# A change to a kernel

A Trainium2 kernel in raw Bass for eight cores. Each change is traced through the code before it is run; then its result is given, and at the end why.

## The inputs

From the reference program:

~~~python
kernel_name = 'mk_seq_preln_d1_jaxref_1024_432f44'
def setup_inputs(seed: int = 0):
    np.random.seed(seed)
    _w = jnp.asarray
    def _L0_attn_setup():
        import jax, jax.numpy as jnp
        import numpy as np
        B, T, D = (4, 4096, 1024)
        def _rmsnorm(y, w):
            return y * jax.lax.rsqrt(jnp.mean(y * y, axis=-1, keepdims=True) + 1e-06) * w
        key = jax.random.key(seed)
        ks = jax.random.split(key, 6)
        std = np.sqrt(2.0 / D).astype(np.float32)
        return {'x': jax.random.normal(ks[0], (B, T, D), dtype=jnp.float32), 'Wr': jax.random.normal(ks[1], (D, D), dtype=jnp.float32) * std, 'Wk': jax.random.normal(ks[2], (D, D), dtype=jnp.float32) * std, 'Wv': jax.random.normal(ks[3], (D, D), dtype=jnp.float32) * std, 'Wo': jax.random.normal(ks[4], (D, D), dtype=jnp.float32) * std, 'decay': jnp.ones((D,), dtype=jnp.float32) * 0.99, 'ln_w': jnp.ones((D,), dtype=jnp.float32)}
    _L0_attn_in = _L0_attn_setup()
    def _L0_ffn_setup():
        import jax, jax.numpy as jnp
        import numpy as np
        ALPHA = 1.0
        key = jax.random.key(seed)
        ks = jax.random.split(key, 7)
        B, S, IN, OUT = (8, 8192, 1024, 1024)
        RANK, DDIM, UDIM = (4, 100, 50)
        return {'hidden_states': jax.random.normal(ks[0], (B, S, IN), dtype=jnp.float32), 'W': jax.random.normal(ks[1], (OUT, IN), dtype=jnp.float32) * 0.02, 'b': jax.random.normal(ks[2], (OUT,), dtype=jnp.float32) * 0.02, 'lora_down': jax.random.normal(ks[3], (RANK, DDIM), dtype=jnp.float32) * 0.1, 'lora_up': jax.random.normal(ks[4], (UDIM, RANK), dtype=jnp.float32) * 0.1, 'down_aux': jax.random.normal(ks[5], (DDIM, IN), dtype=jnp.float32) * 0.03, 'up_aux': jax.random.normal(ks[6], (OUT, UDIM), dtype=jnp.float32) * 0.03}
    _L0_ffn_in = _L0_ffn_setup()
    _d = {
        "L0_attn_x": _L0_attn_in["x"],
        "L0_attn_Wr": _L0_attn_in["Wr"],
        "L0_attn_Wk": _L0_attn_in["Wk"],
        "L0_attn_Wv": _L0_attn_in["Wv"],
        "L0_attn_Wo": _L0_attn_in["Wo"],
        "L0_attn_decay": _L0_attn_in["decay"],
        "L0_attn_ln_w": _L0_attn_in["ln_w"],
        "L0_ffn_W": _L0_ffn_in["W"],
        "L0_ffn_b": _L0_ffn_in["b"],
        "L0_ffn_lora_down": _L0_ffn_in["lora_down"],
        "L0_ffn_lora_up": _L0_ffn_in["lora_up"],
        "L0_ffn_down_aux": _L0_ffn_in["down_aux"],
        "L0_ffn_up_aux": _L0_ffn_in["up_aux"],
    }
    _x0 = _d["L0_attn_x"]
    _d["L0_attn_x"] = jax.random.normal(jax.random.fold_in(jax.random.key(seed), 1), (4, 4096, 1024), dtype=_x0.dtype)
    del _x0
    return _d
~~~

## The kernel

This version passes the check below. Parts that the changes do not touch are left out, as marked.

~~~python
import numpy as np
import contextlib
import ml_dtypes
import concourse.bass as bass
import concourse.mybir as mybir
from concourse.bass_utils import run_bass_kernel_spmd
F32 = mybir.dt.float32
BF16 = mybir.dt.bfloat16
AF = mybir.ActivationFunctionType
ALU = mybir.AluOpType
B, T, D = 4, 4096, 1024
HALF = 2048
LN_CAP = 23.025850929940457
NP, NO, NG = 16, 32, 16
def build_nc():
    nc = bass.Bass("TRN2", target_bir_lowering=False)
    def dram(name, shape, kind="ExternalInput"):
        return nc.dram_tensor(name, shape, F32, kind=kind).ap()
    x_own = dram("x_own", [HALF, D])
    x_pre = dram("x_pre", [HALF, D])
    Wk_h = dram("WkT", [8, 128, D])
    Wv_h = dram("WvT", [8, 128, D])
# ... lines 23 to 31 left out
    id_h = nc.dram_tensor("ident", [128, 128], BF16, kind="ExternalInput").ap()
    out_h = dram("out", [HALF, D], kind="ExternalOutput")
    with contextlib.ExitStack() as stk:
        def sb(name, shape, dtype):
            return stk.enter_context(nc.sbuf_tensor(name, shape, dtype))
        def sem(name):
            return stk.enter_context(nc.semaphore(name))
        WK = sb("WK", [128, 8192], BF16)
        WV = sb("WV", [128, 8192], BF16)
        WR = sb("WR", [128, 8192], BF16)
        WO = sb("WO", [128, 8192], BF16)
        WF = sb("WF", [128, 8192], BF16)
# ... lines 44 to 47 left out
        XT = [sb(f"XT{k}", [128, D], F32) for k in range(3)]
        X1 = [sb(f"X1_{k}", [128, D], F32) for k in range(3)]
        XR = [sb(f"XR{k}", [128, D], F32) for k in range(2)]
        ET = [sb(f"ET{k}", [128, 1024], F32) for k in range(2)]
        KP = sb("KP", [128, 1024], F32)
        STA = [sb(f"STA{k}", [128, 512], F32) for k in range(2)]
        TH = [sb(f"TH{k}", [128, 512], F32) for k in range(2)]
        iota = sb("iota", [128, 1024], F32)
        bb = sb("bb", [128, D], F32)
        ident = sb("ident_t", [128, 128], BF16)
        junk = sb("junk", [128, 128], F32)
        warm = sb("warm", [128, 512], BF16)
        cst = sb("cst_t", [128, 24], F32)
        e8 = sb("e8", [128, 8], F32)
# ... lines 62 to 81 left out
        PS = stk.enter_context(nc.psum_tensor("PS", [128, 8 * 512], F32))
# ... lines 83 to 86 left out
        d_cst = sem("d_cst")
        d_x = [sem(f"d_x{k}") for k in range(8)]
        d_wk = [sem(f"d_wk{k}") for k in range(8)]
        d_wv = [sem(f"d_wv{k}") for k in range(8)]
        d_wr = [sem(f"d_wr{k}") for k in range(8)]
        d_wf = [sem(f"d_wf{k}") for k in range(2)]
        d_wo = [sem(f"d_wo{k}") for k in range(2)]
        d_lora = sem("d_lora")
        d_bb = sem("d_bb")
        d_id = sem("d_id")
        d_xr = [sem(f"d_xr{k}") for k in range(4)]
        d_st = [sem(f"d_st{k}") for k in range(5)]
        p_k, p_v, p_r = sem("p_k"), sem("p_v"), sem("p_r")
        p_s, p_o, p_f, p_m = sem("p_s"), sem("p_o"), sem("p_f"), sem("p_m")
        p_t, p_t2 = sem("p_t"), sem("p_t2")
        v_pro = sem("v_pro")
        v_kc = sem("v_kc")
        v_bn, v_mv, v_ve = sem("v_bn"), sem("v_mv"), sem("v_ve")
        v_bn2, v_mv2, v_ve2 = sem("v_bn2"), sem("v_mv2"), sem("v_ve2")
        v_sq = sem("v_sq")
        v_uk, v_uv = sem("v_uk"), sem("v_uv")
        v_car = sem("v_car")
        v_st, v_cc, v_y = sem("v_st"), sem("v_cc"), sem("v_y")
        v_ss, v_x1, v_oa, v_out = sem("v_ss"), sem("v_x1"), sem("v_oa"), sem("v_out")
        v_m = sem("v_m")
        a_pro = sem("a_pro")
        a_e, a_th = sem("a_e"), sem("a_th")
        a_ap, a_ev = sem("a_ap"), sem("a_ev")
        a_ap2, a_ev2 = sem("a_ap2"), sem("a_ev2")
        g_init = sem("g_init")
        g_wo = sem("g_wo")
        g_rs, g_nb, g_rs2, g_nb2 = sem("g_rs"), sem("g_nb"), sem("g_rs2"), sem("g_nb2")
        g_inv = sem("g_inv")
        g_out = sem("g_out")
        block = stk.enter_context(nc.Block())
        def bank(k, n=1):
            return PS[:, k * 512:(k + n) * 512]
        def lnT_chunk(c):
            q, r = (c // 4) % 4, c % 4
            v = lnT[:, q * 4096:(q + 1) * 4096].rearrange("p (k t) -> p k t", k=8)
            return v[:, :, r * 128:(r + 1) * 128]
        def ln2T_chunk(g):
            s = g % 2
            return ln2T[:, s * 1024:(s + 1) * 1024].rearrange("p (k t) -> p k t", k=8)
        def y_tile(b, m):
            o = (b % 2) * 4096 + m * 512
            return yT[:, o:o + 512]
        def y_chunk(g, m):
            o = ((g // 4) % 2) * 4096 + m * 512 + (g % 4) * 128
            return yT[:, o:o + 128]
        def x_tile(c):
            if c < 8:
                return (XT + X1 + XR)[c]
            return XT[(c - 8) % 3]
        def x_sem(c):
            if c < 8:
                return d_x[c], 16
            return d_x[(c - 8) % 3], 16 * ((c - 8) // 3 + 2)
        def lnc_of(c):
            return lnc[c % 4] if c < 24 else lnc[c % 2]
        def turn_bank(c):
            k = (1, 5, 3, 7)[c % 4] if c < 8 else 6 + c % 2 if c < 23 else 1
            return bank(k).bitcast(BF16)
        def turns_of(n):
            return {3: (8, 9), 4: (10,), 5: (11,), 6: (12,), 7: (13, 14), 8: (15,),
                    }.get(n, (7 + n,) if n > 8 else ())
        def own_chunk(i):
            if i == 0:
                return 23
            return 24 + i // 2 if i < 16 and i % 2 == 1 else None
        def e_own(i):
            s = i % 4
            return ET[s // 2][:, (s % 2) * 512:(s % 2 + 1) * 512]
        def kp_own(i):
            return KP[:, (i % 2) * 512:(i % 2 + 1) * 512]
        def o_bank(g):
            return 6 if g in (13, 15) else 2
        def f_bank(g):
            return {13: 2, 15: 6}.get(g, 4)
        def turn2_bank(g):
            return bank(5 if g < 12 else 1).bitcast(BF16)
        def sq_place(g):
            return bank(4 if g <= 12 else 0)[:, 0:128]
        def x1_of(g):
            return {14: XT[2], 15: KP}.get(g, X1[g % 3])
        def xr_of(g):
            return XT[g - 14] if g >= 14 else XR[g % 2]
        def xr_sem(g):
            return (d_xr[g - 12], 16) if g >= 14 else (d_xr[g % 2], 16 * (g // 2 + 1))
        def st_sem(g):
            return d_st[g - 11] if g >= 14 else d_st[g % 3]
        wf_stage = (X1[0], X1[1])
        wo_stage = (X1[2], XR[1])
        def sync_program(e):
            def x_load(c):
                src = x_pre if c < 16 else x_own
                r = c % 16
                e.dma_start(out=x_tile(c)[:], in_=src[r * 128:(r + 1) * 128, :]
                            ).then_inc(x_sem(c)[0], 16)
            def x_next(c):
                e.wait_ge(a_ap, c - 3 if c < 11 else c - 2)
                x_load(c)
            def residual(g):
                if g == 1:
                    e.wait_ge(g_wo, 8)
                elif 2 <= g < 14:
                    e.wait_ge(v_x1, g - 1)
                elif g >= 14:
                    e.wait_ge(a_ap, 32)
                e.dma_start(out=xr_of(g)[:], in_=x_own[g * 128:(g + 1) * 128, :]
                            ).then_inc(xr_sem(g)[0], 16)
            def store(g):
                if g < 11:
                    e.wait_ge(g_out, g + 1)
                else:
                    e.wait_ge(v_out, g - 10)
                e.dma_start(out=out_h[g * 128:(g + 1) * 128, :], in_=x1_of(g)[:]
                            ).then_inc(st_sem(g), 16)
            e.dma_start(out=cst[:], in_=cst_h).then_inc(d_cst, 16)
            x_load(0)
            e.dma_start(out=ident[:], in_=id_h).then_inc(d_id, 16)
            x_load(2)
            e.wait_ge(d_x[0], 16)
            x_load(4)
            e.wait_ge(d_x[2], 16)
            x_load(6)
            for c in range(8, 28):
                x_next(c)
            residual(0)
            x_next(28)
            residual(1)
            for c in range(29, 32):
                x_next(c)
            for g in range(12):
                residual(g + 2)
                if g >= 1:
                    store(g - 1)
                if g in (6, 7):
                    residual(g + 8)
            for g in range(11, 15):
                store(g)
            for j in range(2):
                cols = slice(j * 512, (j + 1) * 512)
                e.wait_ge(v_out, 5 + j)
                e.dma_start(out=out_h[15 * 128:16 * 128, cols], in_=x1_of(15)[:, cols]
                            ).then_inc(st_sem(15), 16)
            e.wait_ge(d_st[0], 16 * 5)
            e.wait_ge(d_st[1], 16 * 5)
            e.wait_ge(d_st[2], 16 * 4)
            e.wait_ge(d_st[3], 16)
            e.wait_ge(d_st[4], 32)
        def tensor_program(e):
            def block_ready(q):
                e.wait_ge(a_ev, 4 * q + 4)
            def turn(c):
                e.wait_ge(a_ap, c + 1)
                if c == 0:
                    e.wait_ge(d_id, 16)
                if 4 <= c < 8:
                    e.wait_ge(a_ev, c - 3)
                elif 8 <= c < 23:
                    e.wait_ge(v_uv, 2)
                    e.wait_ge(a_ev, c - 1)
                elif c == 23:
                    e.wait_ge(v_uk, 16)
                else:
                    e.wait_ge(a_ev, c)
                for k in range(8):
                    ins = e.transpose(turn_bank(c)[:, k * 128:(k + 1) * 128],
                                      lnc_of(c)[:, k * 128:(k + 1) * 128], ident[:])
                ins.then_inc(p_t, 1)
            def turn_second(g):
                e.wait_ge(a_ap2, g + 1)
                if g == 0:
                    e.wait_ge(v_m, 10)
                elif g < 12:
                    e.wait_ge(v_oa, g)
                else:
                    e.wait_ge(a_ev, 32)
                    e.wait_ge(a_ev2, g)
                src = lnc[2 + g % 2]
                for k in range(8):
                    ins = e.transpose(turn2_bank(g)[:, k * 128:(k + 1) * 128],
                                      src[:, k * 128:(k + 1) * 128], ident[:])
                ins.then_inc(p_t2, 1)
            def proj_half(psum, W, m, q, h):
                for kc in range(8):
                    o = (q % 4) * 4096 + kc * 512 + h * 256
                    ins = e.matmul(psum[:, h * 256:(h + 1) * 256],
                                   W[:, m * 1024 + kc * 128:m * 1024 + (kc + 1) * 128],
                                   lnT[:, o:o + 256], start=(kc == 0), stop=(kc == 7))
                return ins
            def proj(psum, W, m, q):
                for kc in range(8):
                    o = (q % 4) * 4096 + kc * 512
                    ins = e.matmul(psum, W[:, m * 1024 + kc * 128:
                                           m * 1024 + (kc + 1) * 128],
                                   lnT[:, o:o + 512], start=(kc == 0), stop=(kc == 7))
                return ins
            def k_bank(n):
                return 2 * (n % 2)
            def v_bank(n):
                return 6 if n == 1 else 4
            e.wait_ge(v_kc, 3)
            for _ in range(24):
                e.matmul(bank(0), warm[:, 0:128], warm[:], start=True, stop=True)
            turn(0)
            turn(1)
            turn(2)
            e.wait_ge(a_ev, 2)
            e.wait_ge(d_wk[0], 16)
            proj_half(bank(0), WK, 0, 0, 0)
            e.wait_ge(d_wv[0], 16)
            proj_half(bank(4), WV, 0, 0, 0)
            turn(3)
            turn(4)
            e.wait_ge(a_ev, 4)
            proj_half(bank(0), WK, 0, 0, 1)
            proj_half(bank(4), WV, 0, 0, 1)
            turn(5)
            e.wait_ge(d_wk[1], 16)
            proj(bank(2), WK, 1, 0)
            turn(6)
            e.wait_ge(d_wv[1], 16)
            proj(bank(6), WV, 1, 0)
            turn(7)
            e.wait_ge(a_ev, 6)
            proj_half(bank(1), WK, 0, 1, 0)
            proj_half(bank(5), WV, 0, 1, 0)
            e.wait_ge(a_ev, 8)
            proj_half(bank(1), WK, 0, 1, 1).then_inc(p_k, 1)
            proj_half(bank(5), WV, 0, 1, 1).then_inc(p_v, 1)
            proj(bank(3), WK, 1, 1).then_inc(p_k, 1)
            proj(bank(7), WV, 1, 1).then_inc(p_v, 1)
            for n in range(2, NP):
                blk, m = n // 8, n % 8
                if n < 8:
                    e.wait_ge(d_wk[m], 16)
                if n == 8:
                    block_ready(2)
                e.wait_ge(v_uk, n - 1)
                proj(bank(k_bank(n)), WK, m, 2 * blk)
                if n == 8:
                    for c in turns_of(n):
                        turn(c)
                    e.wait_ge(v_uv, n)
                    proj(bank(v_bank(n)), WV, m, 2 * blk)
                    block_ready(3)
                proj(bank(k_bank(n) + 1), WK, m, 2 * blk + 1).then_inc(p_k, 1)
                if n < 8:
                    e.wait_ge(d_wv[m], 16)
                if n != 8:
                    for c in turns_of(n):
                        turn(c)
                    e.wait_ge(v_uv, 1 if n == 2 else n)
                    proj(bank(v_bank(n)), WV, m, 2 * blk)
                proj(bank(v_bank(n) + 1), WV, m, 2 * blk + 1).then_inc(p_v, 1)
            def low_rank(k):
                pair = 2 if k % 2 == 0 else 4
                if k == 0:
                    e.wait_ge(v_uk, 16)
                    e.wait_ge(d_lora, 64)
                elif k == 1:
                    e.wait_ge(v_uv, 16)
                    e.wait_ge(v_m, 1)
                elif k == 2:
# ... lines 353 to 355 left out
                for j in range(2):
                    cols = slice(j * 512, (j + 1) * 512)
                    if k == 0:
                        ins = e.matmul(bank(pair + j)[0:4, :], ldT[:], da[:, cols],
                                       start=True, stop=True)
                    elif k == 1:
                        ins = e.matmul(bank(pair + j)[0:50, :], luT[:], m1[:, cols],
                                       start=True, stop=True)
                    else:
                        kc = k - 2
                        ins = e.matmul(bank(pair + j),
                                       m2[:, kc * 128:(kc + 1) * 128],
                                       uaT[:, cols], start=True, stop=True)
                ins.then_inc(p_m, 1)
            def squares(g):
# ... lines 371 to 382 left out
            def out_proj(g):
# ... lines 384 to 386 left out
                elif g == 13:
                    e.wait_ge(v_uv, 16 + NO)
                elif g >= 14:
                    e.wait_ge(v_x1, g - 1)
# ... lines 391 to 411 left out
                def product(m, j):
                    return e.matmul(bank(o + j), ln2T_chunk(g)[:, m, :],
                                    WF[:, m * 1024 + j * 512:m * 1024 + (j + 1) * 512],
                                    start=(m == 0), stop=(m == 7))
                if g < 15:
                    for m in range(8):
                        product(m, 0)
                        ins = product(m, 1)
                    ins.then_inc(p_f, 1)
                else:
                    for j in range(2):
                        for m in range(8):
                            ins = product(m, j)
                        ins.then_inc(p_f, 1)
            for i in range(NO):
                b, m = i // 8, i % 8
                if m == 0:
                    block_ready(4 + b)
                e.wait_ge(v_uk, 16 + i)
                if i == 0:
                    e.wait_ge(a_ev, 23)
                proj(bank(6), WK, m, 4 + b).then_inc(p_k, 1)
                if i >= 1:
                    e.wait_ge(v_uv, 16 + i)
                proj(bank(7), WV, m, 4 + b).then_inc(p_v, 1)
                if own_chunk(i) is not None and i not in (9, 11, 13):
                    turn(own_chunk(i))
                if i == 9:
                    low_rank(9)
                if b == 0:
                    e.wait_ge(d_wr[m], 16)
                if i >= 1:
                    e.wait_ge(a_th, i)
                proj(bank(0), WR, m, 4 + b).then_inc(p_r, 1)
                if i in (9, 11, 13):
                    turn(own_chunk(i))
                if i < 9:
                    low_rank(i)
                if b >= 1 and m % 2 == 1:
                    g = (b - 1) * 4 + m // 2
# ... lines 452 to 475 left out
        def vector_program(e):
            def stats(c):
                s, n = x_sem(c)
                e.wait_ge(s, n)
                o = (c % 4) * 12
                x = x_tile(c)
                if c >= 4:
                    e.wait_ge(v_mv, c - 3)
                e.bn_stats(bn[:, o:o + 6], x[:, 0:512]).then_inc(v_bn, 1)
                e.bn_stats(bn[:, o + 6:o + 12], x[:, 512:1024]).then_inc(v_bn, 1)
                e.wait_ge(v_bn, 2 * c + 2)
                e.bn_aggr(mv[:, 2 * c:2 * c + 2], bn[:, o:o + 12]).then_inc(v_mv, 1)
                e.wait_ge(v_mv, c + 1)
                e.tensor_scalar_add(ve[:, c:c + 1], mv[:, 2 * c + 1:2 * c + 2], 1e-5
                                    ).then_inc(v_ve, 1)
            e.memset(kc_[:, 0:1], LN_CAP).then_inc(v_kc, 1)
            e.memset(kc_[:, 2:3], -0.5).then_inc(v_kc, 1)
            e.memset(warm[:], 0.0).then_inc(v_kc, 1)
            for c in range(5):
                stats(c)
            e.wait_ge(a_pro, 1)
            e.tensor_scalar_add(e8[:], e8[:], 1.0).then_inc(v_pro, 1)
            e.wait_ge(v_pro, 1)
            e.reciprocal(dec[:], e8[:]).then_inc(v_pro, 1)
            e.wait_ge(v_pro, 2)
            e.tensor_scalar_max(dec[:], dec[:], 1e-7).then_inc(v_pro, 1)
            for b in range(4):
                e.tensor_scalar_add(tb[:, b:b + 1], cst[:, 17:18], 512.0 * b
                                    ).then_inc(v_pro, 1)
            for c in range(5, 8):
                stats(c)
            e.wait_ge(a_pro, 2)
            e.tensor_scalar_mul(nld[:], lnd[:], -1.0).then_inc(v_pro, 1)
            e.tensor_scalar_mul(bpre[:, 0:8], lnd[:], 2047.0).then_inc(v_pro, 1)
            e.tensor_scalar_mul(bpre[:, 8:16], lnd[:], 1023.0).then_inc(v_pro, 1)
            e.wait_ge(v_pro, 10)
            for b in range(4):
                e.tensor_scalar(bown[:, 8 * b:8 * b + 8], lnd[:], tb[:, b:b + 1],
                                LN_CAP, ALU.mult, ALU.add).then_inc(v_pro, 1)
            for n in range(NP):
                m = n % 8
                e.wait_ge(p_k, n + 1)
                e.wait_ge(a_e, n + 1)
                if n == 0:
                    e.wait_ge(a_pro, 3)
                if n >= 1:
                    e.wait_ge(v_uv, n)
                e.scalar_tensor_tensor(KP[:], ET[n % 2][:], cE[:, m:m + 1],
                                       bank(2 * (n % 2), 2), ALU.min, ALU.mult
                                       ).then_inc(v_uk, 1)
                stats(8 + n)
                e.wait_ge(p_v, n + 1)
                e.wait_ge(v_uk, n + 1)
                e.scalar_tensor_tensor(KP[:], KP[:], 1.0, bank(6 if n == 1 else 4, 2),
                                       ALU.mult, ALU.mult,
                                       accum_out=acc[:, n:n + 1]).then_inc(v_uv, 1)
            e.wait_ge(v_uv, 16)
            e.tensor_add(carry[:], acc[:, 0:8], acc[:, 8:16]).then_inc(v_car, 1)
            e.wait_ge(v_car, 1)
# ... lines 535 to 549 left out
            def gate(i):
                b, m = i // 8, i % 8
                e.wait_ge(a_th, i + 1)
                e.wait_ge(v_st, i + 1)
                if b >= 2:
                    e.wait_ge(p_o, 4 * (b - 1))
                e.scalar_tensor_tensor(y_tile(b, m), TH[i % 2][:], 1.0,
                                       STA[i % 2][:], ALU.add, ALU.mult
                                       ).then_inc(v_y, 1)
                e.tensor_copy(carry[:, m:m + 1], STA[i % 2][:, 511:512]
                              ).then_inc(v_cc, 1)
            def sum_squares(g):
                e.wait_ge(p_s, g + 1)
                if g == 0:
                    e.wait_ge(d_id, 16)
                e.scalar_tensor_tensor(
                    junk[:], sq_place(g), 1.0,
                    ident[:], ALU.mult, ALU.mult,
                    accum_out=ssq[:, g:g + 1]).then_inc(v_ss, 1)
                e.wait_ge(v_ss, g + 1)
                e.tensor_scalar(sqe[:, g:g + 1], ssq[:, g:g + 1], 1.0 / 1024.0, 4e-6,
                                ALU.mult, ALU.add).then_inc(v_sq, 1)
            def residual(g):
                e.wait_ge(p_o, g + 1)
                e.wait_ge(g_inv, g + 1)
                s, n = xr_sem(g)
                e.wait_ge(s, n)
                if 3 <= g < 14:
                    e.wait_ge(d_st[g % 3], 16 * (g // 3))
                x1 = x1_of(g)
                e.scalar_tensor_tensor(x1[:], bank(o_bank(g), 2), inv[:, g:g + 1],
                                       xr_of(g)[:], ALU.mult, ALU.add
                                       ).then_inc(v_x1, 1)
                o = (g % 4) * 12
                e.wait_ge(v_x1, g + 1)
                e.bn_stats(bn[:, o:o + 6], x1[:, 0:512]).then_inc(v_bn2, 1)
                e.bn_stats(bn[:, o + 6:o + 12], x1[:, 512:1024]).then_inc(v_bn2, 1)
                e.wait_ge(v_bn2, 2 * g + 2)
                e.bn_aggr(mv[:, 64 + 2 * g:66 + 2 * g], bn[:, o:o + 12]
                          ).then_inc(v_mv2, 1)
                e.wait_ge(v_mv2, g + 1)
                e.tensor_scalar_add(ve[:, 32 + g:33 + g], mv[:, 65 + 2 * g:66 + 2 * g],
                                    1e-5).then_inc(v_ve2, 1)
            def finish(g):
                x1 = x1_of(g)
                e.wait_ge(p_f, g + 1)
                e.wait_ge(a_ap2, g + 1)
                e.tensor_tensor(x1[:], x1[:], bank(f_bank(g), 2), ALU.add
                                ).then_inc(v_oa, 1)
                if g < 11:
                    return
                e.wait_ge(v_oa, g + 1 if g < 14 else 16)
                e.tensor_tensor(x1[:], x1[:], bb[:], ALU.add).then_inc(v_out, 1)
            def finish_last():
                x1 = x1_of(15)
                e.wait_ge(a_ap2, 16)
                e.tensor_tensor(x1[:], x1[:], bb[:], ALU.add).then_inc(v_oa, 1)
                finish(14)
                for j in range(2):
                    cols = slice(j * 512, (j + 1) * 512)
                    e.wait_ge(p_f, 16 + j)
                    e.tensor_tensor(x1[:, cols], x1[:, cols], bank(f_bank(15) + j),
                                    ALU.add).then_inc(v_out, 1)
            done = 0
            for i in range(NO):
                b, m = i // 8, i % 8
                e.wait_ge(p_k, 16 + i + 1)
                e.wait_ge(a_e, 16 + i + 1)
                e.scalar_tensor_tensor(kp_own(i), e_own(i), 1.0, bank(6),
                                       ALU.min, ALU.mult).then_inc(v_uk, 1)
                if b <= 1 and m % 2 == 0:
                    stats(24 + i // 2)
                if i > done:
                    gate(done)
                    done += 1
                e.wait_ge(p_v, 16 + i + 1)
                e.wait_ge(v_uk, 16 + i + 1)
                e.tensor_tensor(kp_own(i), kp_own(i), bank(7), ALU.mult
                                ).then_inc(v_uv, 1)
                e.wait_ge(v_uv, 16 + i + 1)
                if b == 0:
                    e.wait_ge(v_car, 2)
# ... lines 632 to 641 left out
                    sum_squares(g)
                    gate(done)
                    done += 1
                    residual(g)
                    if g >= 1:
                        finish(g - 1)
            sum_squares(12)
            residual(12)
            sum_squares(13)
            residual(13)
            finish(11)
            sum_squares(14)
            residual(14)
            sum_squares(15)
            residual(15)
            finish(12)
            finish(13)
            finish_last()
        def scalar_program(e):
            def x_load(c):
                e.dma_start(out=x_tile(c)[:], in_=x_pre[c * 128:(c + 1) * 128, :]
                            ).then_inc(x_sem(c)[0], 16)
            def staging_free(c):
                if c >= 4:
                    e.wait_ge(p_t, c - 3 if c < 26 else c - 1)
            def normalise(c):
                e.wait_ge(g_nb, c + 1)
                staging_free(c)
                e.activation(out=lnc_of(c)[:], in_=x_tile(c)[:], func=AF.Identity,
                             bias=nb[:, c:c + 1], scale=rs[:, c:c + 1]
                             ).then_inc(a_ap, 1)
            def evacuate(c):
                e.wait_ge(p_t, c + 1)
                if c >= 16:
                    e.wait_ge(p_v, 8 if c < 24 else 16)
                e.activation(out=lnT_chunk(c),
                             in_=turn_bank(c).rearrange("p (k t) -> p k t", k=8),
                             func=AF.Copy).then_inc(a_ev, 1)
            def decay_prefix(n):
                blk, m = n // 8, n % 8
                if n >= 2:
                    e.wait_ge(v_uk, n - 1)
                e.activation(out=ET[n % 2][:], in_=iota[:], func=AF.Exp,
                             scale=nld[:, m:m + 1],
                             bias=bpre[:, n:n + 1]).then_inc(a_e, 1)
            def decay_own(i):
                m = i % 8
                if i < 4:
                    e.wait_ge(v_uk, 15 + i // 2)
                else:
                    e.wait_ge(v_uk, 16 + i - 3)
                e.activation(out=e_own(i), in_=iota[:, 0:512], func=AF.Exp,
                             scale=lnd[:, m:m + 1],
                             bias=bown[:, i:i + 1]).then_inc(a_e, 1)
            def tanh(i):
                e.wait_ge(p_r, i + 1)
                if i >= 2:
                    e.wait_ge(v_y, i - 1)
                e.activation(out=TH[i % 2][:], in_=bank(0), func=AF.Tanh, scale=0.5
                             ).then_inc(a_th, 1)
            def normalise_second(g):
                e.wait_ge(g_nb2, g + 1)
                if g < 2:
                    e.wait_ge(p_t, 23 + g)
                else:
                    e.wait_ge(p_t2, g - 1)
                k = 32 + g
                e.activation(out=lnc[2 + g % 2][:], in_=x1_of(g)[:],
                             func=AF.Identity, bias=nb[:, k:k + 1],
                             scale=rs[:, k:k + 1]).then_inc(a_ap2, 1)
            def evacuate_second(g):
                e.wait_ge(p_t2, g + 1)
                if g >= 2:
                    e.wait_ge(p_f, g - 1)
                e.activation(out=ln2T_chunk(g),
                             in_=turn2_bank(g).rearrange("p (k t) -> p k t", k=8),
                             func=AF.Copy).then_inc(a_ev2, 1)
            x_load(1)
            x_load(3)
            e.wait_ge(v_kc, 1)
            e.activation(out=kc_[:, 1:2], in_=kc_[:, 0:1], func=AF.Exp
                         )
            e.wait_ge(d_x[1], 16)
            x_load(5)
            normalise(0)
            for c in range(1, 8):
                normalise(c)
                if c == 1:
                    x_load(7)
                evacuate(c - 1)
                if c == 2:
                    e.wait_ge(d_cst, 16)
                    e.activation(out=e8[:], in_=cst[:, 0:8], func=AF.Exp, scale=-1.0
                                 ).then_inc(a_pro, 1)
                if c == 5:
                    e.wait_ge(v_pro, 3)
                    e.activation(out=lnd[:], in_=dec[:], func=AF.Ln
                                 ).then_inc(a_pro, 1)
                    e.wait_ge(a_pro, 2)
                    e.activation(out=cE[:], in_=lnd[:], func=AF.Exp, scale=2047.0,
                                 bias=kc_[:, 0:1]).then_inc(a_pro, 1)
            evacuate(7)
            e.wait_ge(g_init, 1)
            e.wait_ge(v_pro, 10)
            decay_prefix(0)
            decay_prefix(1)
            for n in range(NP):
                for c in turns_of(n):
                    evacuate(c)
                if n + 2 < NP:
                    decay_prefix(n + 2)
                normalise(8 + n)
            e.wait_ge(v_pro, 14)
            decay_own(0)
            decay_own(1)
            for i in range(NO):
                b, m = i // 8, i % 8
                if own_chunk(i) is not None and i not in (9, 11, 13):
                    evacuate(own_chunk(i))
                tanh(i)
                if i in (9, 11, 13):
                    evacuate(own_chunk(i))
                if m % 2 == 1 and i >= 11:
                    evacuate_second((b - 1) * 4 + m // 2 - 1)
# ... lines 766 to 781 left out
        def gpsimd_program(e):
            def rsqrt_first(c):
                e.wait_ge(v_ve, c + 1)
                if c == 0:
                    e.wait_ge(v_kc, 2)
                e.tensor_tensor(rs[:, c:c + 1], ve[:, c:c + 1], kc_[:, 2:3], ALU.pow
                                ).then_inc(g_rs, 1)
                e.wait_ge(g_rs, c + 1)
                e.tensor_scalar(nb[:, c:c + 1], mv[:, 2 * c:2 * c + 1],
                                rs[:, c:c + 1], -1.0, ALU.mult, ALU.mult
                                ).then_inc(g_nb, 1)
            def rsqrt_gate(g):
                e.wait_ge(v_sq, g + 1)
                e.tensor_tensor(inv[:, g:g + 1], sqe[:, g:g + 1], kc_[:, 2:3], ALU.pow
                                ).then_inc(g_inv, 1)
            def bias(g):
                e.wait_ge(v_oa, g + 1)
                if g == 0:
                    e.wait_ge(d_bb, 16)
                x1 = x1_of(g)
                e.tensor_tensor(x1[:], x1[:], bb[:], ALU.add).then_inc(g_out, 1)
            def rsqrt_second(g):
                c = 32 + g
                e.wait_ge(v_ve2, g + 1)
                e.tensor_tensor(rs[:, c:c + 1], ve[:, c:c + 1], kc_[:, 2:3], ALU.pow
                                ).then_inc(g_rs2, 1)
                e.wait_ge(g_rs2, g + 1)
                e.tensor_scalar(nb[:, c:c + 1], mv[:, 2 * c:2 * c + 1],
                                rs[:, c:c + 1], -1.0, ALU.mult, ALU.mult
                                ).then_inc(g_nb2, 1)
            def weights(dst, src, m, s):
                e.dma_start(out=dst[:, m * 1024:(m + 1) * 1024], in_=src[m]
                            ).then_inc(s[m], 16)
            e.wait_ge(d_x[0], 16)
            weights(WK, Wk_h, 0, d_wk)
            weights(WV, Wv_h, 0, d_wv)
            rsqrt_first(0)
            weights(WK, Wk_h, 1, d_wk)
            rsqrt_first(1)
            weights(WV, Wv_h, 1, d_wv)
            rsqrt_first(2)
            e.iota(iota[:], pattern=[[1, 1024]], base=0, channel_multiplier=0,
                   allow_small_or_imprecise_dtypes=True).then_inc(g_init, 1)
            for m in range(2, 7):
                rsqrt_first(m + 1)
                weights(WK, Wk_h, m, d_wk)
                weights(WV, Wv_h, m, d_wv)
            weights(WK, Wk_h, 7, d_wk)
            weights(WV, Wv_h, 7, d_wv)
            def wf_load(kc):
                if kc >= 2:
                    e.wait_ge(v_m, 2 + kc - 1)
                e.dma_start(out=wf_stage[kc % 2][:], in_=Wf_h[kc]
                            ).then_inc(d_wf[kc % 2], 16)
            def wo_load(kc):
                if kc >= 2:
                    e.wait_ge(g_wo, kc - 1)
                e.dma_start(out=wo_stage[kc % 2][:], in_=Wo_h[kc]
                            ).then_inc(d_wo[kc % 2], 16)
            e.dma_start(out=ldT[:], in_=ldT_h).then_inc(d_lora, 16)
            e.dma_start(out=luT[:], in_=luT_h).then_inc(d_lora, 16)
            e.dma_start(out=da, in_=da_h).then_inc(d_lora, 16)
            e.dma_start(out=uaT[:], in_=uaT_h).then_inc(d_lora, 16)
            e.wait_ge(a_ap, 8)
            for c in range(8, 24):
                rsqrt_first(c)
                if 14 <= c < 22:
                    weights(WR, Wr_h, c - 14, d_wr)
                if 15 <= c < 23:
                    wo_load(c - 15)
# ... lines 852 to 861 left out
            e.dma_start(out=bb[:], in_=b_h.broadcast_to((128, D))).then_inc(d_bb, 16)
            rsqrt_first(24)
            rsqrt_first(25)
            wf_load(2)
            wf_load(3)
            rsqrt_first(26)
            wf_load(4)
            wf_load(5)
            rsqrt_first(27)
            wf_load(6)
            wf_load(7)
            rsqrt_first(28)
            for g in range(16):
                rsqrt_gate(g)
# ... lines 876 to 878 left out
                if g < 3:
                    rsqrt_first(29 + g)
        block.sync(sync_program)
        block.tensor(tensor_program)
# ... lines 883 to 887 left out
def kernel(**inputs):
    global _nc_cache
    def arr(name):
        return np.ascontiguousarray(np.asarray(inputs[name], dtype=np.float32))
    def by_feature(w):
        return np.ascontiguousarray(
            w.reshape(8, 128, 8, 128).transpose(0, 3, 2, 1).reshape(8, 128, D))
    def by_row(w):
        return np.ascontiguousarray(w.T.reshape(8, 128, D))
    x = arr("L0_attn_x")
    shared = {
# ... lines 899 to 907 left out
        "uaT": np.ascontiguousarray(arr("L0_ffn_up_aux").T),
        "ident": np.eye(128, dtype=ml_dtypes.bfloat16),
    }
    decay8 = arr("L0_attn_decay").reshape(8, 128).T
# ... lines 912 to 916 left out
    for cid in range(8):
# ... lines 918 to 923 left out
        in_maps.append(dict(
            shared, cst=cst,
            x_own=np.ascontiguousarray(x[b, h * HALF:(h + 1) * HALF]),
            x_pre=np.ascontiguousarray(x[b, 0:HALF])))
    res = run_bass_kernel_spmd(nc, in_maps, core_ids=list(range(8)))
    out = np.empty((B, T, D), np.float32)
# ... lines 930 to 934 left out
~~~

## The check

Each version is built for the chip and then run in the instruction-level simulator with its race detector on. The run must end, and the outputs must be finite and agree with the reference within bounds. A version can fail by a data race, a semaphore race, a deadlock, NaN or inf, wrong values, a read of memory that it has not written, or a refusal by the build. The simulator fills memory that was never written with NaN and refuses most reads of bytes that still belong to an earlier tile. The race detector takes semaphore waits and drains, with what follows from them, as order. Queue order serves between TensorE's matmuls and transposes, except in the row-tile case below; on another engine it does not order a compute instruction's write after an earlier compute instruction's read, whatever the distance. It also counts as data races, when nothing orders them, two engines on one PSUM bank and 32-partition quadrant, reads included; two matmuls from different row tiles of one tiling mode into one bank and quadrant; and two Pool instructions in which different Q7 cores both read or both write the same 16 partitions, the cores being counted from each operand's start partition. A wait on an engine's compute instruction covers its earlier compute instructions. Most reads of SBUF or PSUM bytes last written under another tensor's name are refused, padding included.

## Change 1, to the kernel above

~~~diff
--- before.py
+++ after.py
@@ -104,7 +104,7 @@
         v_bn, v_mv, v_ve = sem("v_bn"), sem("v_mv"), sem("v_ve")
         v_bn2, v_mv2, v_ve2 = sem("v_bn2"), sem("v_mv2"), sem("v_ve2")
         v_sq = sem("v_sq")
-        v_uk, v_uv = sem("v_uk"), sem("v_uv")
+        v_uk, v_uv, v_ev = sem("v_uk"), sem("v_uv"), sem("v_ev")
         v_car = sem("v_car")
         v_st, v_cc, v_y = sem("v_st"), sem("v_cc"), sem("v_y")
         v_ss, v_x1, v_oa, v_out = sem("v_ss"), sem("v_x1"), sem("v_oa"), sem("v_out")
@@ -140,16 +140,22 @@
             return XT[(c - 8) % 3]
         def x_sem(c):
             if c < 8:
-                return d_x[c], 16
-            return d_x[(c - 8) % 3], 16 * ((c - 8) // 3 + 2)
+                return d_x[c], 32 if c < 2 else 16
+            k = (c - 8) % 3
+            return d_x[k], 16 * ((c - 8) // 3 + (3 if k < 2 else 2))
         def lnc_of(c):
             return lnc[c % 4] if c < 24 else lnc[c % 2]
         def turn_bank(c):
-            k = (1, 5, 3, 7)[c % 4] if c < 8 else 6 + c % 2 if c < 23 else 1
+            k = (1, 5, 3, 7, 1, 5, 7, 7)[c] if c < 8 else 6 + c % 2 if c < 23 else 1
             return bank(k).bitcast(BF16)
         def turns_of(n):
             return {3: (8, 9), 4: (10,), 5: (11,), 6: (12,), 7: (13, 14), 8: (15,),
                     }.get(n, (7 + n,) if n > 8 else ())
+        def wait_turned(e, c):
+            if c in (6, 7):
+                e.wait_ge(v_ev, c - 5)
+            else:
+                e.wait_ge(a_ev, c + 1 if c < 6 else c - 1)
         def own_chunk(i):
             if i == 0:
                 return 23
@@ -184,7 +190,7 @@
                 e.dma_start(out=x_tile(c)[:], in_=src[r * 128:(r + 1) * 128, :]
                             ).then_inc(x_sem(c)[0], 16)
             def x_next(c):
-                e.wait_ge(a_ap, c - 3 if c < 11 else c - 2)
+                e.wait_ge(a_ap, 7 if c < 11 else c - 2)
                 x_load(c)
             def residual(g):
                 if g == 1:
@@ -202,14 +208,23 @@
                     e.wait_ge(v_out, g - 10)
                 e.dma_start(out=out_h[g * 128:(g + 1) * 128, :], in_=x1_of(g)[:]
                             ).then_inc(st_sem(g), 16)
+            for c in range(2):
+                e.dma_start(out=x_tile(c)[0:64], in_=x_pre[c * 128:c * 128 + 64, :]
+                            ).then_inc(x_sem(c)[0], 16)
+            e.dma_start(out=ident[:], in_=id_h).then_inc(d_id, 16)
             e.dma_start(out=cst[:], in_=cst_h).then_inc(d_cst, 16)
-            x_load(0)
-            e.dma_start(out=ident[:], in_=id_h).then_inc(d_id, 16)
+            e.wait_ge(d_x[1], 32)
             x_load(2)
-            e.wait_ge(d_x[0], 16)
+            e.wait_ge(d_wk[0], 16)
+            x_load(3)
+            e.wait_ge(d_x[3], 16)
             x_load(4)
-            e.wait_ge(d_x[2], 16)
+            e.wait_ge(d_wk[1], 16)
+            x_load(5)
+            e.wait_ge(d_x[4], 16)
             x_load(6)
+            e.wait_ge(d_x[5], 16)
+            x_load(7)
             for c in range(8, 28):
                 x_next(c)
             residual(0)
@@ -237,20 +252,20 @@
             e.wait_ge(d_st[4], 32)
         def tensor_program(e):
             def block_ready(q):
-                e.wait_ge(a_ev, 4 * q + 4)
+                wait_turned(e, 4 * q + 3)
             def turn(c):
                 e.wait_ge(a_ap, c + 1)
                 if c == 0:
                     e.wait_ge(d_id, 16)
                 if 4 <= c < 8:
-                    e.wait_ge(a_ev, c - 3)
+                    wait_turned(e, (0, 1, 3, 6)[c - 4])
                 elif 8 <= c < 23:
                     e.wait_ge(v_uv, 2)
-                    e.wait_ge(a_ev, c - 1)
+                    wait_turned(e, c - 2)
                 elif c == 23:
                     e.wait_ge(v_uk, 16)
                 else:
-                    e.wait_ge(a_ev, c)
+                    wait_turned(e, c - 1)
                 for k in range(8):
                     ins = e.transpose(turn_bank(c)[:, k * 128:(k + 1) * 128],
                                       lnc_of(c)[:, k * 128:(k + 1) * 128], ident[:])
@@ -262,7 +277,7 @@
                 elif g < 12:
                     e.wait_ge(v_oa, g)
                 else:
-                    e.wait_ge(a_ev, 32)
+                    wait_turned(e, 31)
                     e.wait_ge(a_ev2, g)
                 src = lnc[2 + g % 2]
                 for k in range(8):
@@ -287,36 +302,43 @@
                 return 2 * (n % 2)
             def v_bank(n):
                 return 6 if n == 1 else 4
+            def zeros(count):
+                for _ in range(count):
+                    e.matmul(bank(6), warm[:, 0:128], warm[:], start=True, stop=True)
+            def quarter(m, q, h):
+                e.wait_ge(d_wk[m], 16)
+                ins_k = proj_half(bank(2 * m + q), WK, m, q, h)
+                e.wait_ge(d_wv[m], 16)
+                ins_v = proj_half(bank(4 + 2 * m + q), WV, m, q, h)
+                return ins_k, ins_v
             e.wait_ge(v_kc, 3)
-            for _ in range(24):
-                e.matmul(bank(0), warm[:, 0:128], warm[:], start=True, stop=True)
+            zeros(28)
             turn(0)
+            zeros(5)
             turn(1)
+            zeros(5)
+            e.wait_ge(a_ev, 2)
+            quarter(0, 0, 0)
             turn(2)
-            e.wait_ge(a_ev, 2)
-            e.wait_ge(d_wk[0], 16)
-            proj_half(bank(0), WK, 0, 0, 0)
-            e.wait_ge(d_wv[0], 16)
-            proj_half(bank(4), WV, 0, 0, 0)
             turn(3)
-            turn(4)
             e.wait_ge(a_ev, 4)
-            proj_half(bank(0), WK, 0, 0, 1)
-            proj_half(bank(4), WV, 0, 0, 1)
-            turn(5)
+            quarter(0, 0, 1)
             e.wait_ge(d_wk[1], 16)
             proj(bank(2), WK, 1, 0)
-            turn(6)
+            turn(4)
             e.wait_ge(d_wv[1], 16)
             proj(bank(6), WV, 1, 0)
+            turn(5)
+            turn(6)
+            e.wait_ge(a_ev, 6)
+            quarter(0, 1, 0)
             turn(7)
-            e.wait_ge(a_ev, 6)
-            proj_half(bank(1), WK, 0, 1, 0)
-            proj_half(bank(5), WV, 0, 1, 0)
-            e.wait_ge(a_ev, 8)
-            proj_half(bank(1), WK, 0, 1, 1).then_inc(p_k, 1)
-            proj_half(bank(5), WV, 0, 1, 1).then_inc(p_v, 1)
-            proj(bank(3), WK, 1, 1).then_inc(p_k, 1)
+            proj_half(bank(3), WK, 1, 1, 0)
+            wait_turned(e, 7)
+            ins_k, ins_v = quarter(0, 1, 1)
+            ins_k.then_inc(p_k, 1)
+            ins_v.then_inc(p_v, 1)
+            proj_half(bank(3), WK, 1, 1, 1).then_inc(p_k, 1)
             proj(bank(7), WV, 1, 1).then_inc(p_v, 1)
             for n in range(2, NP):
                 blk, m = n // 8, n % 8
@@ -429,7 +451,7 @@
                     block_ready(4 + b)
                 e.wait_ge(v_uk, 16 + i)
                 if i == 0:
-                    e.wait_ge(a_ev, 23)
+                    wait_turned(e, 22)
                 proj(bank(6), WK, m, 4 + b).then_inc(p_k, 1)
                 if i >= 1:
                     e.wait_ge(v_uv, 16 + i)
@@ -504,6 +526,11 @@
                                     ).then_inc(v_pro, 1)
             for c in range(5, 8):
                 stats(c)
+            for c in (6, 7):
+                e.wait_ge(p_t, c + 1)
+                e.tensor_copy(lnT_chunk(c),
+                              turn_bank(c).rearrange("p (k t) -> p k t", k=8)
+                              ).then_inc(v_ev, 1)
             e.wait_ge(a_pro, 2)
             e.tensor_scalar_mul(nld[:], lnd[:], -1.0).then_inc(v_pro, 1)
             e.tensor_scalar_mul(bpre[:, 0:8], lnd[:], 2047.0).then_inc(v_pro, 1)
@@ -658,9 +685,6 @@
             finish(13)
             finish_last()
         def scalar_program(e):
-            def x_load(c):
-                e.dma_start(out=x_tile(c)[:], in_=x_pre[c * 128:(c + 1) * 128, :]
-                            ).then_inc(x_sem(c)[0], 16)
             def staging_free(c):
                 if c >= 4:
                     e.wait_ge(p_t, c - 3 if c < 26 else c - 1)
@@ -716,31 +740,29 @@
                 e.activation(out=ln2T_chunk(g),
                              in_=turn2_bank(g).rearrange("p (k t) -> p k t", k=8),
                              func=AF.Copy).then_inc(a_ev2, 1)
-            x_load(1)
-            x_load(3)
+            for c in range(2):
+                e.dma_start(out=x_tile(c)[64:128],
+                            in_=x_pre[c * 128 + 64:c * 128 + 128, :]
+                            ).then_inc(x_sem(c)[0], 16)
             e.wait_ge(v_kc, 1)
             e.activation(out=kc_[:, 1:2], in_=kc_[:, 0:1], func=AF.Exp
                          )
-            e.wait_ge(d_x[1], 16)
-            x_load(5)
             normalise(0)
             for c in range(1, 8):
                 normalise(c)
-                if c == 1:
-                    x_load(7)
-                evacuate(c - 1)
+                if c < 7:
+                    evacuate(c - 1)
                 if c == 2:
                     e.wait_ge(d_cst, 16)
                     e.activation(out=e8[:], in_=cst[:, 0:8], func=AF.Exp, scale=-1.0
                                  ).then_inc(a_pro, 1)
-                if c == 5:
+                if c == 7:
                     e.wait_ge(v_pro, 3)
                     e.activation(out=lnd[:], in_=dec[:], func=AF.Ln
                                  ).then_inc(a_pro, 1)
                     e.wait_ge(a_pro, 2)
                     e.activation(out=cE[:], in_=lnd[:], func=AF.Exp, scale=2047.0,
                                  bias=kc_[:, 0:1]).then_inc(a_pro, 1)
-            evacuate(7)
             e.wait_ge(g_init, 1)
             e.wait_ge(v_pro, 10)
             decay_prefix(0)
@@ -812,22 +834,25 @@
             def weights(dst, src, m, s):
                 e.dma_start(out=dst[:, m * 1024:(m + 1) * 1024], in_=src[m]
                             ).then_inc(s[m], 16)
-            e.wait_ge(d_x[0], 16)
+            e.wait_ge(d_x[0], 32)
             weights(WK, Wk_h, 0, d_wk)
             weights(WV, Wv_h, 0, d_wv)
             rsqrt_first(0)
-            weights(WK, Wk_h, 1, d_wk)
             rsqrt_first(1)
-            weights(WV, Wv_h, 1, d_wv)
-            rsqrt_first(2)
             e.iota(iota[:], pattern=[[1, 1024]], base=0, channel_multiplier=0,
                    allow_small_or_imprecise_dtypes=True).then_inc(g_init, 1)
-            for m in range(2, 7):
-                rsqrt_first(m + 1)
+            e.wait_ge(d_x[2], 16)
+            weights(WK, Wk_h, 1, d_wk)
+            weights(WV, Wv_h, 1, d_wv)
+            for c in range(2, 7):
+                rsqrt_first(c)
+            e.wait_ge(d_x[6], 16)
+            weights(WK, Wk_h, 2, d_wk)
+            weights(WV, Wv_h, 2, d_wv)
+            rsqrt_first(7)
+            for m in range(3, 8):
                 weights(WK, Wk_h, m, d_wk)
                 weights(WV, Wv_h, m, d_wv)
-            weights(WK, Wk_h, 7, d_wk)
-            weights(WV, Wv_h, 7, d_wv)
             def wf_load(kc):
                 if kc >= 2:
                     e.wait_ge(v_m, 2 + kc - 1)
~~~

### Trace

1. The diff in order.
- New semaphore `v_ev`.
- `x_sem`: 32 for chunks 0 and 1; later chunks on `d_x[0]` and `d_x[1]` start at 48.
- `turn_bank`: chunks 0..7 use banks 1,5,3,7,1,5,7,7.
- `wait_turned`: maps "chunk c is in lnT" to `v_ev` for chunks 6 and 7, otherwise to `a_ev`.
- Sync: half loads of chunks 0 and 1, paced loads 2..7, `a_ap >= 7` for chunks 8..10.
- Tensor: warm-up goes to bank 6, the prologue is reordered, and several `a_ev` waits are rewritten.
- Vector: copies chunks 6 and 7 from PSUM to lnT.
- Scalar: loses evacuations 6 and 7 and its whole-chunk loads, gains the two half loads, and moves Ln/cE to c == 7.
- Pool: weight loads, rsqrt and iota are reordered.

2. `a_ev` recount. The ACT loop runs c = 1..7 with `if c < 7: evacuate(c - 1)`, so chunks 0..5 give 1..6. Chunk 8 then gives 7, chunk 11 gives 10, chunk 31 gives 30. `wait_turned` yields c+1 for c < 6 and c-1 for c >= 8: 7, 10, 30. The counts match.

3. Converted waits. `block_ready(2)` is chunk 11, `a_ev >= 10`; `block_ready(3)` is 14; `block_ready(7)` is 30. `turn(24)` waits for chunk 23, 22. `turn_second` for g >= 12 waits for chunk 31, 30, which is reachable where 32 would not be. At i == 0, chunk 22 gives 21. Does any direct `a_ev` wait keep an old total? The printed ones left are 2, 4 and 6 in the prologue, all below the point where numbering shifts. Part of `low_rank`, `squares`, `out_proj`, `ffn` and the tail of scalar_program are left out, so they are not judged.

4. PSUM banks on TensorE, prologue first.
- `zeros(28)` writes bank 6, which no other engine is reading; `turn(0)` bank 1, `turn(1)` bank 5.
- `quarter(0,0,0)` writes banks 0 and 4 after `a_ev >= 2`, reading chunks 0 and 1.
- `turn(2)` bank 3, `turn(3)` bank 7. After `a_ev >= 4`, `quarter(0,0,1)` and the whole `proj(bank(2), WK, 1, 0)` have chunks 0..3.
- `turn(4)` rewrites bank 1 after `wait_turned(0)`, so ACT has finished reading chunk 0 there. `turn(5)` rewrites bank 5 after chunk 1.
- `turn(6)` rewrites bank 7 after `wait_turned(3)`, `a_ev >= 4`: the last ACT read of bank 7 is complete.

5. Second half of the prologue. `a_ev >= 6` covers chunks 4 and 5, freeing banks 1 and 5 and providing their lnT columns, so `quarter(0,1,0)` is ordered. `turn(7)` reuses bank 7: can it run while Vector still reads chunk 6? Its index list gives `wait_turned(6)`, which is `v_ev >= 1`, so that read is done. `proj_half(bank(3), WK, 1, 1, 0)` needs chunk 2 out of bank 3 and has it from `a_ev >= 6`. Then `wait_turned(e, 7)` is `v_ev >= 2`; it orders `quarter(0,1,1)`, the other half of bank 3, and `proj(bank(7), WV, 1, 1)` after the last Vector read.

6. Accumulation bits. Bank 3 gets half 0, then half 1 with `start=True`. The Trainium skill's PSUM page says the first matmul clears bits over the whole bank but not data. Half 0 has already run kc 0..7 and nothing more is added to it, so its sums remain. Banks 0, 1, 4 and 5 follow the same sequence, with no interleaved open group. Bank 6's zeros are replaced by the start of `proj(bank(6), WV, 1, 0)`.

7. Signals for pairs 0 and 1. `p_k` = 1 is on the last K matmul of bank 1, then `p_v` = 1 on bank 5, `p_k` = 2 on bank 3, `p_v` = 2 on bank 7. Vector's n = 0 read of `bank(0, 2)` starts after 1; TensorE is then on banks 5, 3 and 7. At n = 2, bank 0 is rewritten after `v_uk >= 1` and bank 4 after `v_uv >= 1`. The order holds.

8. Later turns. `turn(8)` uses bank 6, with `v_uv >= 2` for the V product and `v_ev >= 1`. `turn(9)` uses bank 7 with `v_ev >= 2`. `turn(10)` reuses bank 6 after chunk 8, `a_ev >= 7`. Middle trip `turn(15)`: bank 7 after chunk 13, 12. Bank reuse is covered.

9. The new Vector copies. Source is bf16 PSUM, destination bf16 SBUF, both [128, 8, 128]; Vector may read PSUM in any dtype. `p_t >= c + 1` precedes each. Chunks 22 and 23 later overwrite the same lnT columns from ACT: is that write ordered after Vector's? `evacuate(c)` waits `p_v >= 8`, and TensorE passed `v_ev >= 2` before any `p_v`. This also orders the matmul reads. Closed.

10. Deadlock in the prologue. Vector copy 7 needs `turn(7)`, hence `a_ap >= 8`, hence `normalise(7)`: `g_nb >= 8` and `p_t >= 4`. ACT's preceding `evacuate(5)` needs `turn(5)`, after `d_wv[1]`. Pool issues WK1/WV1 after `d_x[2]`, which depends only on `d_x[1] >= 32`. Pool's `d_x[6]` wait needs sync: load 3 follows `d_wk[0]`, load 5 follows `d_wk[1]`, load 6 follows `d_x[4]`. WK1 is issued before that wait, so no cycle forms.

11. `a_pro`. Vector waits for 1 after stats(4); ACT gives it at c == 2, after `evacuate(1)`. Moving Ln to c == 7 needs `v_pro >= 3`, given by Vector before its copies. Vector's `a_pro >= 2` comes after the copies; ACT's Ln comes after `normalise(7)`, not after the copies. `v_pro` still totals 10 for `decay_prefix(0)`. No circle here.

12. Load semaphores. `d_x[0]` gets 16 from each of two queues, and every printed wait is for 32. A partial count cannot satisfy it, which meets the Trainium skill's DMA warning about shared semaphores. Chunk 8 raises it to 48, matching 16*(0+3); chunk 11 waits 64; chunk 10 on `d_x[2]` waits 32. May chunk 8's increment overtake Pool's wait on 32, or chunk 10's Pool's wait on `d_x[2]`? Both are issued after `a_ap >= 7`, which needs `g_nb >= 7`, later on Pool than both waits. XT[0..2] have also been read by then: `normalise(6)` stands after `normalise(0..2)` and the stats. Chunk 11 waits `a_ap >= 9`, releasing chunk 8.

13. Removed waits. ACT's `d_x[1]` wait only paced a load. `normalise(1)` still has stats(1), with 32, through `g_nb`. The halves `[0:64]` and `[64:128]` cover all 128 partitions from matching source rows. `ident` keeps `d_id`, `cst` keeps `d_cst`, and iota keeps `g_init`; rsqrt 0..7 all appear once.

14. Weighing. The riskiest access is Vector's double use of bank 7 for chunks 6 and 7, closed by `wait_turned(e, (0, 1, 3, 6)[c - 4])` and `wait_turned(e, 7)`. The remaining doubt is an old `a_ev` total in unprinted lines. No fault follows from the printed code, so a pass is forecast.

Verdict before the run: it passes the check (chance of passing: 88 in 100).

### Result

The version passed the check. It also gave the right result on a Trainium2 chip.

## Why change 1 passed

A near version failed with a data race:

~~~text
PsumBankConflict: PSUM bank conflict (core 0): PE WRITE(PS) and the earlier DVE READ(PS) both use PSUM bank 3, partitions 0-31, and nothing orders them: the earlier instruction is DVE instruction #43 and engine PE is only synchronized with DVE instructions through #42.
Prior Instruction I-3058 : DVE TensorCopy out=[dt.bfloat16@lnT_set+4352:[[16384, 128], [512, 8], [1, 128]]] in=[dt.bfloat16@PS_set+3072:[[8192, 128], [1, 1024]]]  update:S[v_ev]++1
[cut]
~~~

From that version to this one:

~~~diff
--- before.py
+++ after.py
@@ -147,5 +147,5 @@
             return lnc[c % 4] if c < 24 else lnc[c % 2]
         def turn_bank(c):
-            k = (1, 5, 3, 7)[c % 4] if c < 8 else 6 + c % 2 if c < 23 else 1
+            k = (1, 5, 3, 7, 1, 5, 7, 7)[c] if c < 8 else 6 + c % 2 if c < 23 else 1
             return bank(k).bitcast(BF16)
         def turns_of(n):
@@ -259,5 +259,5 @@
                     e.wait_ge(d_id, 16)
                 if 4 <= c < 8:
-                    wait_turned(e, c - 4)
+                    wait_turned(e, (0, 1, 3, 6)[c - 4])
                 elif 8 <= c < 23:
                     e.wait_ge(v_uv, 2)
@@ -334,12 +334,11 @@
             quarter(0, 1, 0)
             turn(7)
-            quarter(1, 1, 0)
+            proj_half(bank(3), WK, 1, 1, 0)
             wait_turned(e, 7)
             ins_k, ins_v = quarter(0, 1, 1)
             ins_k.then_inc(p_k, 1)
             ins_v.then_inc(p_v, 1)
-            ins_k, ins_v = quarter(1, 1, 1)
-            ins_k.then_inc(p_k, 1)
-            ins_v.then_inc(p_v, 1)
+            proj_half(bank(3), WK, 1, 1, 1).then_inc(p_k, 1)
+            proj(bank(7), WV, 1, 1).then_inc(p_v, 1)
             for n in range(2, NP):
                 blk, m = n // 8, n % 8
~~~

The change could most easily have broken where Vector takes over copying chunks 6 and 7 out of PSUM while TensorE goes on reusing those banks.

In the near version `(1, 5, 3, 7)[c % 4]` puts chunk 6 in bank 3. The message names a DVE TensorCopy that reads `PS` from element 3072 (3 x 1024 bf16, so bank 3) into `lnT` at 4352 (4096 + 256, chunk 6) and increments `v_ev`. The PE write is likely the K product of `quarter(1, 1, 0)`, `bank(2 * m + q)` = bank 3. It stood before `wait_turned(e, 7)`, and no `v_ev` wait came earlier, hence "only synchronized with DVE instructions through #42".

Here chunk 6 sits in bank 7. Bank 3 last held chunk 2, which ACT copied, and `e.wait_ge(a_ev, 6)` covers that before `proj_half(bank(3), WK, 1, 1, 0)`. `turn(7)` waits for chunk 6 through `(0, 1, 3, 6)[c - 4]`, that is `v_ev >= 1`. Bank 7's product is one `proj` after `wait_turned(e, 7)`, `v_ev >= 2`. In the near version its first half would also have met the chunk 7 copy (not run to that report).

The rule, one bank and quadrant for one engine at a time unless ordered, comes from the message and the PSUM skill page.

The trace in hindsight. The forecast was right. Step 5 decided it: it asks whether bank 7 can be reused during the chunk 6 copy, and names chunk 2, not a Vector copy, as bank 3's last tenant.

One false step: step 12, "every printed wait is for 32". On `d_x[0]`, `stats(8)` waits 48 and `stats(11)` 64; 32 holds only for the two half loads, and the step's own later lines give 48 and 64.

Steps 3 and 14 left a doubt about old `a_ev` totals in `low_rank`, `squares`, `out_proj`, `ffn` and the tail of scalar_program; the simulator pass and the correct chip run settle it for this version.

To carry over. When copies out of PSUM move from one engine to another, list for each bank its last reader and check that the next TensorE write there follows a wait on the semaphore that the new engine increments.
